# A change to a kernel

A Trainium2 kernel in raw Bass. Each change is traced through the code before it is run; then its result is given, and at the end why.

## The inputs

The reference program's inputs, by name, type and shape:

~~~text
L0_attn_x: float32 [2, 1024, 128]
L0_attn_Wq: float32 [128, 128]
L0_attn_bq: float32 [128]
L0_attn_Wk: float32 [128, 128]
L0_attn_bk: float32 [128]
L0_attn_Wv: float32 [128, 128]
L0_attn_bv: float32 [128]
L0_attn_Wa: float32 [16, 128]
L0_attn_ba: float32 [16]
L0_attn_Wb: float32 [16, 128]
L0_attn_bb: float32 [16]
L0_attn_conv_q: float32 [128, 1, 4]
L0_attn_conv_k: float32 [128, 1, 4]
L0_attn_conv_v: float32 [128, 1, 4]
L0_attn_Wo: float32 [128, 128]
L0_attn_bo: float32 [128]
L0_ffn_w_gate: float32 [352, 128]
L0_ffn_w_up: float32 [352, 128]
L0_ffn_w_down: float32 [128, 352]
L1_attn_Wqkv: float32 [128, 384]
L1_attn_bqkv: float32 [384]
L1_attn_Wproj: float32 [128, 128]
L1_attn_bproj: float32 [128]
L1_ffn_gate_w: float32 [128, 8]
L1_ffn_sh_gate: float32 [128, 256]
L1_ffn_sh_up: float32 [128, 256]
L1_ffn_sh_down: float32 [256, 128]
L1_ffn_rt_gate: float32 [8, 128, 256]
L1_ffn_rt_up: float32 [8, 128, 256]
L1_ffn_rt_down: float32 [8, 256, 128]
~~~

## The kernel

This version passes the check below. Parts that the changes do not touch are left out, as marked.

~~~python
import concourse.bass as bass
from concourse import mybir
from contextlib import ExitStack
F32 = mybir.dt.float32
BF16 = mybir.dt.bfloat16
I32 = mybir.dt.int32
ALU = mybir.AluOpType
ACT = mybir.ActivationFunctionType
AX = mybir.AxisListType
BATCH, SEQ, D = 2, 1024, 128
TOKENS = BATCH * SEQ
P = 128
TILES = TOKENS // P
BANK = 512
# ... lines 15 to 24 left out
def wait(eng, sem, value):
    if not isinstance(value, int) or value > 0:
        eng.wait_ge(sem, value)
class Chain:
    def __init__(self, eng, sem):
        self.eng, self.sem, self.n = eng, sem, 0
    def mark(self, instruction):
        instruction.then_inc(self.sem, 1)
        self.n += 1
        return self.n
    def link(self, instruction):
        self.mark(instruction)
        self.eng.wait_ge(self.sem, self.n)
class Kernel:
    def __init__(self, nc, ctx):
        self.nc, self.ctx, self.stage = nc, ctx, 0
# ... lines 41 to 43 left out
        self.s_ident = self.sem("s_ident")
# ... lines 45 to 47 left out
    def sb(self, name, shape, dt=F32, ctx=None):
        return (ctx or self.ctx).enter_context(self.nc.sbuf_tensor(name, shape, dt))
    def ps(self, name, shape, dt=F32, ctx=None):
        return (ctx or self.ctx).enter_context(self.nc.psum_tensor(name, shape, dt))
    def sem(self, name):
        if self.stage_sems is None:
            return self.ctx.enter_context(self.nc.semaphore(name))
        self.stage_sems.append(self.nc.alloc_semaphore(name=name))
        return self.stage_sems[-1]
# ... lines 57 to 66 left out
class Norm:
    def __init__(self, k, tag, ctx, xn=None):
# ... lines 69 to 76 left out
        self.s_var = k.sem(f"s_var{tag}")
        self.s_half = k.sem(f"s_half{tag}")
        self.s_rstd = k.sem(f"s_rstd{tag}")
        self.s_xn = k.sem(f"s_xn{tag}")
    def on_vector_stats(self, ch):
# ... lines 82 to 91 left out
        nc.vector.tensor_scalar(self.var[:, :], tmp[:, 4, :], 1.0 / D, LN_EPS, ALU.mult, ALU.add).then_inc(self.s_var, 1)
# ... lines 93 to 98 left out
    def on_vector_apply(self, dve, at=0, count=TILES):
# ... lines 100 to 103 left out
class Quant:
# ... lines 105 to 117 left out
    def on_vector(self, ch, src, slot, s_y):
# ... lines 119 to 125 left out
        nc.vector.scalar_tensor_tensor(self.y[:, slot, :], xs, ONE_BELOW, magic, ALU.mult, ALU.add).then_inc(s_y, 1)
# ... lines 127 to 131 left out
class Prepare:
    WIDTH = 6 * D + FF
    def __init__(self, k, a, rows_drams, delta, gu, ctx):
        self.k, self.nc, self.a, self.rows_drams, self.delta = k, k.nc, a, rows_drams, delta
# ... lines 136 to 140 left out
        (self.s_x, self.s_w, self.s_zero, self.s_cleared, self.s_dve, self.s_y, self.s_round, self.s_wq, self.s_tp, self.s_ready) = (
            k.sem(n) for n in ("s_x", "s_w", "s_zeroed", "s_cleared", "s_wdve", "s_wy", "s_wround", "s_wq", "s_wtp", "s_wready"))
    def on_sync(self, sp):
        raw, a = self.raw, self.a
        sp.dma_start(raw[:, 6 * D:], a["w_down"]).then_inc(self.s_w, 16)
        for m, w in enumerate((a["w_gate"], a["w_up"])):
            sp.dma_start(raw[:, (3 * m) * D:(3 * m + 2) * D].rearrange("p (t c) -> p t c", t=2),
                         w[0:2 * P, :].rearrange("(t p) c -> p t c", p=P)).then_inc(self.s_w, 16)
            sp.dma_start(raw[0:FF - 2 * P, (3 * m + 2) * D:(3 * m + 3) * D], w[2 * P:FF, :]).then_inc(self.s_w, 16)
# ... lines 150 to 155 left out
        sp.wait_ge(self.delta.s_w, 16 * self.delta.LOADS)
# ... lines 157 to 169 left out
    def on_vector(self, dve):
        nc, ch = self.nc, Chain(dve, self.s_dve)
# ... lines 172 to 175 left out
        dve.wait_ge(self.s_w, 5 * 16)
        self.q.on_vector(ch, self.raw[:, :], 0, self.s_y)
        dve.wait_ge(self.s_x, 16)
    def on_tensor(self, pe):
# ... lines 180 to 187 left out
        ins.then_inc(self.s_tp, 1)
    def on_scalar(self, act):
        nc, k = self.nc, self.k
        act.wait_ge(self.s_tp, 1)
# ... lines 192 to 195 left out
def fp4_ffn(k, tag, a, rows_drams=None, moe=None, delta=None):
    nc = k.nc
    PAIRS = TILES // 2
# ... lines 199 to 201 left out
    with ExitStack() as ctx:
# ... lines 203 to 214 left out
        tp = k.ps(f"htp{tag}", [P, 2, BANK], ctx=ctx)
# ... lines 216 to 218 left out
        (s_ldve, s_xdve, s_xy, s_xround, s_xq, s_xtp, s_xqT, s_gu, s_silu, s_h, s_hdve, s_hy, s_hround, s_hq, s_tp, s_hqT,
         s_yd, s_res) = (k.sem(f"{n}{tag}") for n in names)
        with nc.Block() as block:
# ... lines 222 to 230 left out
            def _(dve):
# ... lines 232 to 242 left out
                def residual(j):
                    dve.wait_ge(s_yd, j + 1)
                    xs = k.x[:, 2 * j:2 * j + 2, :].rearrange("p t c -> p (t c)")
                    nc.vector.scalar_tensor_tensor(xs, y[:, j % 2, 0:2 * D], 0.5, xs, ALU.mult, ALU.add).then_inc(s_res, 1)
# ... lines 247 to 264 left out
            def _(pool):
# ... lines 266 to 271 left out
                def finish_h(j):
# ... lines 273 to 275 left out
                    wait(pool, s_tp, j)
# ... lines 277 to 289 left out
            def _(pe):
# ... lines 291 to 305 left out
                def turn_h(j):
# ... lines 307 to 309 left out
                    for s in range(2):
                        for t, (o, n) in enumerate(KT):
                            ins = nc.tensor.transpose(tp[0:n, s, t * P:(t + 1) * P], hq[:, s, o:o + n], k.ident[:, :])
                    ins.then_inc(s_tp, 1)
# ... lines 314 to 330 left out
                for j in range(PAIRS):
                    if j + 2 < PAIRS:
# ... lines 333 to 338 left out
            def _(act):
                def columns(g):
                    act.wait_ge(s_xtp, g + 1)
                    nc.scalar.copy(xqT[:, g * XTILES * P:(g + 1) * XTILES * P], tp[:, g % 2, :]).then_inc(s_xqT, 1)
                def gate(j):
                    act.wait_ge(s_gu, j + 1)
                    wait(act, s_h, j)
                    nc.scalar.activation(silu[:, :, :], gu[:, :, 0, 0:FF], ACT.Silu).then_inc(s_silu, 1)
                def hidden_columns(j):
                    act.wait_ge(s_tp, j + 1)
                    wait(act, s_yd, j)
                    nc.scalar.copy(hqT[:, :, 0:2, :].rearrange("p s t c -> p s (t c)"), tp[:, :, 0:2 * P])
                    nc.scalar.copy(hqT[0:KT[2][1], :, 2, :], tp[0:KT[2][1], :, 2 * P:3 * P]).then_inc(s_hqT, 1)
# ... lines 352 to 355 left out
                gate(0)
                columns(2)
                gate(1)
                for j in range(PAIRS):
                    if j + 2 < PAIRS:
                        gate(j + 2)
# ... lines 362 to 367 left out
CHUNK = 32
CHUNKS = SEQ // CHUNK
NC = BATCH * CHUNKS
PAIRS = CHUNK // 2
NORM_EPS = 1e-6
class Delta:
    def __init__(self, k, ctx):
        self.k, self.nc = k, k.nc
        self.same_head = k.sb("same_head", [P, P], ctx=ctx)
        self.channel = k.sb("channel", [P, DH], ctx=ctx)
        self.ones = k.sb("ones", [P, P], ctx=ctx)
        self.pick = k.sb("pick", [P, DH, P], ctx=ctx)
        self.place = k.sb("place", [P, DH, P], ctx=ctx)
        self.wT = k.sb("d_wT", [P, 3, P], ctx=ctx)
        self.gT = k.sb("d_gT", [P, 2, HEADS], ctx=ctx)
        self.bias = k.sb("d_bias", [P, 5], ctx=ctx)
# ... lines 384 to 389 stand in the diff
    def on_sync(self, sp, w):
        for m, name in enumerate("qkv"):
            sp.dma_start(self.wT[:, m, :], w[f"w{name}T"]).then_inc(self.s_w, 16)
            sp.dma_start(self.bias[:, m:m + 1], w[f"b{name}"]).then_inc(self.s_w, 16)
            sp.dma_start(self.taps[:, m, :], w[f"conv_{name}"]).then_inc(self.s_w, 16)
        for m, name in enumerate("ab"):
            sp.dma_start(self.gT[:, m, :], w[f"w{name}T"]).then_inc(self.s_w, 16)
            sp.dma_start(self.bias[:, 3 + m:4 + m], w[f"b{name}"]).then_inc(self.s_w, 16)
        sp.dma_start(self.woT[:, :], w["woT"]).then_inc(self.s_w, 16)
        sp.dma_start(self.bo[:, :], w["bo"].to_broadcast([P, P])).then_inc(self.s_w, 16)
    def on_gpsimd(self, pool):
        nc = self.nc
        nc.gpsimd.memset(self.ones[:, :], 1.0).then_inc(self.s_mask, 1)
# ... lines 403 to 405 left out
        nc.gpsimd.affine_select(out=heads(self.same_head), in_=heads(self.ones), compare_op=ALU.is_ge, fill=0.0, base=0,
# ... lines 407 to 410 left out
    def on_vector(self, dve):
# ... lines 412 to 414 left out
        nc.vector.tensor_reduce(self.channel[:, :], k.ident[:, :].rearrange("p (h e) -> p e h", e=DH), AX.X,
                                ALU.add).then_inc(self.s_maskv, 1)
# ... lines 417 to 421 left out
def delta_attention(k, delta):
    with ExitStack() as ctx:
        qT = k.sb("qT", [P, CHUNK, NC], ctx=ctx)
        kT = k.sb("kT", [P, CHUNK, NC], ctx=ctx)
        decay = k.sb("decay", [P, CHUNK, NC], ctx=ctx)
        nab = k.sb("nab", [P, CHUNK, NC], ctx=ctx)
        bv = k.sb("bv", [P, CHUNK, NC], ctx=ctx)
        delta_front(k, delta, qT, kT, decay, nab, bv)
        with ExitStack() as inner:
            hist = k.sb("hist", [P, 2, PAIRS, DH, NC], ctx=inner)
            qa = k.sb("qa", [P, PAIRS, NC], ctx=inner)
            s1 = k.sb("s1", [P, 2, PAIRS, NC], ctx=inner)
            delta_scan(k, delta, hist, qT, kT, decay, nab, bv, qa, s1)
            z = k.ps("z", [P, TOKENS], ctx=inner)
            first = k.sb("first", [P, PAIRS, DH, NC], ctx=inner)
            qw = k.sb("qw", [P, PAIRS, NC], ctx=inner)
            zT = k.sb("zT", [P, CHUNK, NC], ctx=inner)
            za = k.sb("za", [P, PAIRS, NC], ctx=inner)
            zw = k.sb("zw", [P, PAIRS, NC], ctx=inner)
            delta_starts(k, delta, hist, first, qT, qa, nab, bv, decay, s1, qw, z, zT, za, zw)
            delta_out(k, delta, hist, first, z, kT, decay, s1, qw, zT, za, zw, bv, nab)
def delta_front(k, delta, qT, kT, decay, nab, bv):
    nc = k.nc
    PAD = SEQ + TAPS
    LEAD = TAPS // 2
    NB = TOKENS // BANK
    PERB = BANK // CHUNK
    PER_SEQ = SEQ // BANK
    GROUP = BANK // P
    Q, K, V = 0, 1, 2
    PROJECTED = [(m, c) for m in (K, Q, V) for c in range(NB)]
    BETA, DECAY = 3 * NB, 4 * NB
    def by_step(ap, c):
        return ap[:, :, c * PERB:(c + 1) * PERB].rearrange("p t n -> p n t")
    def by_chunk(ap):
        return ap.rearrange("p (n t) -> p n t", t=CHUNK)
    with ExitStack() as ctx:
        ln = Norm(k, "_d", ctx)
        xnT = k.sb("xnT_d", [P, TOKENS], ctx=ctx)
        gwide = k.sb("d_gwide", [P, 2, P], ctx=ctx)
        diag = k.sb("d_diag", [P, TAPS, P], ctx=ctx)
        pad = k.sb("pad", [P, 3, BATCH, PAD], ctx=ctx)
# ... lines 464 to 482 stand in the diff
                ln.on_gpsimd(pool)
                nc.gpsimd.memset(pad[:, :, :, 0:LEAD], 0.0)
                nc.gpsimd.memset(pad[:, :, :, LEAD + SEQ:PAD], 0.0).then_inc(s_pad, 1)
                for j in range(TAPS):
                    nc.gpsimd.tensor_scalar(diag[:, j, :], k.ident[:, :], delta.taps[:, V, j:j + 1], None, ALU.mult).then_inc(s_diag, 1)
                nc.gpsimd.tensor_copy(from_row[:, :, :], k.ident[0:TILES, 0:TILES].unsqueeze(2).to_broadcast([TILES, TILES, P]))
                nc.gpsimd.memset(to_row[:, :, :], 0.0).then_inc(s_sel, 1)
                pool.wait_ge(s_sel, 1)
                nc.gpsimd.memset(to_row[:, :, :].rearrange("p a b -> p (a b)")[:, ::TILES + 1], 1.0).then_inc(s_sel, 1)
                for m in range(2):
                    nc.gpsimd.tensor_copy(gwide[:, m, :].rearrange("p (h d) -> p h d", d=DH),
                                          delta.gT[:, m, :].unsqueeze(2).to_broadcast([P, HEADS, DH])).then_inc(s_g, 1)
            @block.tensor
            def _(pe):
                def turn(g):
                    wait(pe, s_xT, g - 1)
                    for t in range(GROUP * g, GROUP * (g + 1)):
                        pe.wait_ge(ln.s_xn, t + 1)
                        ins = nc.tensor.transpose(tp[:, g % 2, (t % GROUP) * P:(t % GROUP + 1) * P], ln.xn[:, t, :], k.ident[:, :])
                    ins.then_inc(s_tp, 1)
                def project(n):
                    m, c = PROJECTED[n]
                    wait(pe, s_xT, c + 1)
                    wait(pe, s_used, n - 3)
                    nc.tensor.matmul(ps[:, n % 4, :], delta.wT[:, m, :], xnT[:, c * BANK:(c + 1) * BANK],
                                     start=True, stop=True).then_inc(s_pj, 1)
                def gates(first, m):
                    for c in range(NB):
                        n = first + c
                        pe.wait_ge(s_used, n - 3)
                        nc.tensor.matmul(ps[:, n % 4, :], gwide[:, m, :], xnT[:, c * BANK:(c + 1) * BANK],
                                         start=True, stop=True).then_inc(s_pj, 1)
                def value_conv(c):
                    b, o = c // PER_SEQ, c % PER_SEQ * BANK
                    pe.wait_ge(s_used, 2 * NB + PER_SEQ * (b + 1))
                    wait(pe, s_value, c - 1)
                    for j in range(TAPS):
                        ins = nc.tensor.matmul(cv[:, c % 2, :], diag[:, j, :], pad[:, V, b, o + j:o + j + BANK],
                                               start=(j == 0), stop=(j == TAPS - 1))
                    ins.then_inc(s_cvv, 1)
                def key_sums():
# ... lines 524 to 530 stand in the diff
                    pe.wait_ge(s_inv, 1)
                    wait(pe, s_fin, c - 1)
                    for s in range(GROUP * c, GROUP * (c + 1)):
# ... lines 534 to 546 stand in the diff
                project(0)
                turn(2)
                project(1)
                turn(3)
                for n in range(2, 3 * NB):
                    project(n)
                pe.wait_ge(s_diag, TAPS)
                value_conv(0)
                value_conv(1)
                pe.wait_ge(s_g, 2)
                gates(BETA, 1)
                value_conv(2)
                value_conv(3)
# ... lines 560 to 570 stand in the diff
                    act.wait_ge(s_tp, g + 1)
                    nc.scalar.copy(xnT[:, g * BANK:(g + 1) * BANK], tp[:, g % 2, :]).then_inc(s_xT, 1)
                def projected(n):
                    m, c = PROJECTED[n]
                    b, o = c // PER_SEQ, c % PER_SEQ * BANK
                    act.wait_ge(s_pj, n + 1)
                    nc.scalar.activation(pad[:, m, b, LEAD + o:LEAD + o + BANK], ps[:, n % 4, :], ACT.Silu,
                                         bias=delta.bias[:, m:m + 1]).then_inc(s_used, 1)
                def key(b):
                    at = slice(b * SEQ, (b + 1) * SEQ)
# ... lines 581 to 598 stand in the diff
                act.preload_act_table(ACT.Silu)
                act.wait_ge(s_pad, 1)
                columns(0)
                columns(1)
                projected(0)
                columns(2)
                projected(1)
                columns(3)
                for n in range(2, 3 * NB):
                    projected(n)
                key(0)
                value(0)
                value(1)
# ... lines 612 to 634 stand in the diff
                def tap(m, b, j):
                    dst, src, by = conv[:, m, b, :], pad[:, m, b, j:j + SEQ], delta.taps[:, m, j:j + 1]
                    if j == 0:
                        ins = nc.vector.tensor_scalar(dst, src, by, None, ALU.mult)
                    else:
                        ins = nc.vector.scalar_tensor_tensor(dst, src, by, dst, ALU.mult, ALU.add)
                    if j < TAPS - 1:
                        ch.link(ins)
                    else:
                        ins.then_inc(s_cvk if m == K else s_cvq, 1)
                def taps(m, b, at):
                    if at[0] == 0:
                        dve.wait_ge(s_used, (0 if m == K else NB) + PER_SEQ * (b + 1))
                    for j in at:
                        tap(m, b, j)
                ln.on_vector_stats(Chain(dve, s_ldve))
                ln.on_vector_apply(dve)
                dve.wait_ge(ln.s_xn, TILES)
                nc.vector.tensor_tensor(k.x[:, :, :], k.x[:, :, :], delta.bo[:, :].unsqueeze(1).to_broadcast([P, TILES, D]), ALU.add)
                dve.wait_ge(s_pad, 1)
                every = tuple(range(TAPS))
                taps(K, 0, every)
                taps(K, 1, every)
                taps(Q, 0, every)
                taps(Q, 1, every)
# ... lines 660 to 683 stand in the diff
        outer1 = k.sb("outer1", [P, 2, DH, NC], ctx=ctx)
        decayed = k.sb("decayed", [P, 2, DH, NC], ctx=ctx)
        wt = k.sb("wt", [P, 2, 3, NC], ctx=ctx)
# ... lines 687 to 692 stand in the diff
        outer2_own = k.sb("outer2_own", [P, DH, NC], ctx=ctx)
        s_init, s_key, s_kk, s_cross, s_ga, s_aa, s_ub = (
            k.sem(n) for n in ("s_init", "s_key", "s_kk", "s_cross", "s_ga", "s_aa", "s_ub"))
        s_prod, s_sum, s_u, s_y, s_w, s_o1, s_o2, s_dec, s_added, s_state, s_kept = (
            [k.sem(f"{n}{kind}") for kind in range(2)]
            for n in ("s_prod", "s_sum", "s_u", "s_ga_u", "s_wt", "s_outer1_", "s_outer2_", "s_dec", "s_added", "s_state", "s_kept"))
        def by_pair(ap):
            return ap.rearrange("p (q t) n -> p q t n", t=2)
        def before(kind, p):
# ... lines 702 to 704 left out
        def key(p, t):
            return keys[:, p % 2, :, t]
        def spread(ap):
            return ap.unsqueeze(1).to_broadcast([P, DH, NC])
        with nc.Block() as block:
            @block.gpsimd
            def _(pool):
                def factors(p):
                    nc.gpsimd.tensor_tensor(aa[:, p, :], decay[:, 2 * p, :], decay[:, 2 * p + 1, :], ALU.mult).then_inc(s_aa, 1)
                    nc.gpsimd.tensor_tensor(qa[:, p, :], qT[:, 2 * p, :], decay[:, 2 * p, :], ALU.mult)
# ... lines 715 to 718 left out
                def add_first(kind, p):
                    pool.wait_ge(s_dec[kind], p + 1)
                    pool.wait_ge(s_o1[kind], p + 1)
                    nc.gpsimd.tensor_tensor(decayed[:, kind], decayed[:, kind], outer1[:, kind], ALU.add).then_inc(s_added[kind], 1)
                nc.gpsimd.memset(start[:, OWN], 0.0).then_inc(s_init, 1)
                nc.gpsimd.tensor_copy(start[:, THROUGH], delta.channel[:, :].unsqueeze(2).to_broadcast([P, DH, NC])).then_inc(s_init, 1)
                def join_own(p):
                    pool.wait_ge(s_added[OWN], p + 1)
                    pool.wait_ge(s_o2[OWN], p + 1)
                    nc.gpsimd.tensor_tensor(hist[:, OWN, p], decayed[:, OWN], outer2_own[:, :, :], ALU.add).then_inc(s_state[OWN], 1)
# ... lines 729 to 731 left out
                decays(THROUGH, 0)
                for p in range(PAIRS):
                    add_first(THROUGH, p)
                    decays(OWN, p)
                    if p + 1 < PAIRS:
                        decays(THROUGH, p + 1)
                    if p + 2 < PAIRS:
                        factors(p + 2)
                    add_first(OWN, p)
                    join_own(p)
            @block.scalar
            def _(act):
                nc.scalar.copy(ga[:, :, 1, :], by_pair(decay[:, :, :])[:, :, 1, :]).then_inc(s_ga, 1)
                for p in range(PAIRS):
# ... lines 746 to 751 stand in the diff
                    for half in range(2):
                        for e in range(half * HALF, (half + 1) * HALF):
                            ins = nc.tensor.matmul(keys[:, p % 2, half, :, e % HALF, :], delta.pick[:, e, :], kT[:, 2 * p:2 * p + 2, :],
                                                   start=True, stop=True)
                    ins.then_inc(s_key, 1)
                def add_rows(kind, p):
                    pe.wait_ge(s_prod[kind], p + 1)
                    wait(pe, s_kept[kind], p)
                    for e in range(DH):
                        ins = nc.tensor.matmul(sums[:, kind, 0], k.ident[:, :], prod[:, kind, e // HALF, :, e % HALF, :],
# ... lines 762 to 766 left out
                    ins = nc.tensor.matmul(outer2[:, h], delta.same_head[:, :], kk[:, h * DH:(h + 1) * DH, :], start=True, stop=True)
                ins.then_inc(s_cross, 1)
                expand(1)
                add_rows(THROUGH, 0)
                for p in range(PAIRS):
                    add_rows(OWN, p)
                    if p + 1 < PAIRS:
                        add_rows(THROUGH, p + 1)
                    if p + 2 < PAIRS:
# ... lines 776 to 781 stand in the diff
                    dve.wait_ge(s_key, p + 1)
                    wait(dve, s_state[kind], p)
                    state = before(kind, p).rearrange("p (a e) n -> p a (e n)", e=HALF).unsqueeze(2)
                    nc.vector.tensor_tensor(prod[:, kind].rearrange("p a t e n -> p a t (e n)"), state.to_broadcast([P, 2, 2, HALF * NC]),
                                            keys[:, p % 2].rearrange("p a t e n -> p a t (e n)"), ALU.mult).then_inc(s_prod[kind], 1)
                def weights(kind, p):
                    two = slice(2 * p, 2 * p + 2)
                    dve.wait_ge(s_sum[kind], p + 1)
                    u = sums[:, kind, 1]
                    nc.vector.tensor_tensor(u, sums[:, kind, 0], nab[:, two, :], ALU.mult).then_inc(s_u[kind], 1)
                    dve.wait_ge(s_u[kind], p + 1)
                    if kind == OWN:
                        u = sums[:, kind, 2]
                        nc.vector.tensor_tensor(u, sums[:, kind, 1], bv[:, two, :], ALU.add).then_inc(s_ub, 1)
# ... lines 796 to 799 left out
                    nc.vector.tensor_tensor(wt[:, kind, 2, :], u[:, 1, :], wt[:, kind, 0, :], ALU.add).then_inc(s_w[kind], 1)
                def outers(kind, p):
                    nc.vector.tensor_tensor(halves(outer1[:, kind]), halves(spread(wt[:, kind, 1, :])), key(p, 0),
                                            ALU.mult).then_inc(s_o1[kind], 1)
                    dve.wait_ge(s_w[kind], p + 1)
# ... lines 805 to 808 left out
                def join_through(p):
                    dve.wait_ge(s_o2[THROUGH], p + 1)
                    dve.wait_ge(s_added[THROUGH], p + 1)
                    nc.vector.tensor_tensor(hist[:, THROUGH, p], decayed[:, THROUGH], outer2[:, THROUGH], ALU.add).then_inc(s_state[THROUGH], 1)
                nc.vector.tensor_tensor(kk[:, :, :], by_pair(kT[:, :, :])[:, :, 0, :], by_pair(kT[:, :, :])[:, :, 1, :],
                                        ALU.mult).then_inc(s_kk, 1)
                dve.wait_ge(s_init, 2)
                product(THROUGH, 0)
                dve.wait_ge(s_cross, 1)
                later = by_pair(nab[:, :, :])[:, :, 1, :]
                for h in range(2):
                    at = slice(h * DH, (h + 1) * DH)
                    nc.vector.tensor_tensor(ga[:, at, 0, :], outer2[:, h], later[:, at, :], ALU.mult).then_inc(s_ga, 1)
                dve.wait_ge(s_ga, 3)
                nc.vector.tensor_tensor(later, later, by_pair(decay[:, :, :])[:, :, 0, :], ALU.mult).then_inc(s_ga, 1)
                dve.wait_ge(s_ga, 4)
                for p in range(PAIRS):
                    weights(THROUGH, p)
                    outers(THROUGH, p)
                    product(OWN, p)
                    join_through(p)
                    if p + 1 < PAIRS:
# ... lines 831 to 836 stand in the diff
    PIECES = 4
    PIECE = PAIRS // PIECES
    with ExitStack() as ctx:
        fin = k.sb("fin", [P, 2, 4, BATCH, P], ctx=ctx)
        R = k.sb("R", [P, 2, BATCH, P], ctx=ctx)
        S = k.sb("S", [P, 2, BATCH, P], ctx=ctx)
        psR = k.ps("psR", [P, BATCH, BANK], ctx=ctx)
        psS = k.ps("psS", [P, 2, BANK // P, P], ctx=ctx)
        s_fin, s_chain, s_R, s_T, s_S, s_z, s_piece, s_early = (
            k.sem(n) for n in ("s_fin2", "s_chain", "s_R", "s_T", "s_S", "s_z", "s_piece", "s_early"))
        s_fin = [s_fin, k.sem("s_fin3")]
# ... lines 848 to 851 left out
        with nc.Block() as block:
            @block.gpsimd
            def _(pool):
                def first_weights(piece, step):
                    at = slice(piece * PIECE, (piece + 1) * PIECE)
# ... lines 857 to 862 left out
                    elif step == 2:
                        pool.wait_ge(s_piece, 2 * piece + 1)
                        nc.gpsimd.tensor_tensor(own, own, of_first(bv[:, :, :]), ALU.add).then_inc(s_piece, 1)
                    else:
                        pool.wait_ge(s_piece, 2 * piece + 2)
                        nc.gpsimd.tensor_tensor(qw[:, at, :], own, of_first(qT[:, :, :]), ALU.mult)
                nc.gpsimd.memset(R[:, 0, :, :], 0.0).then_inc(s_R, BATCH)
                for c in range(CHUNKS - 1):
                    if c >= 4:
                        pool.wait_ge(s_chain, BATCH * (c - 3))
                    nc.gpsimd.tensor_copy(*spread(0, c)).then_inc(s_fin[0], 1)
# ... lines 874 to 881 left out
            def _(pe):
                def wide(kind, c, b):
                    return fin[:, kind, c % 4, b, :]
                def z_of(c):
                    pe.wait_ge(s_S, c + 1)
                    for b in range(BATCH):
                        o = b * SEQ + c * CHUNK
                        ins = nc.tensor.matmul(z[:, o:o + CHUNK], S[:, c % 2, b, :], qT[:, :, b * CHUNKS + c], start=True, stop=True)
                    ins.then_inc(s_z, 1)
                for c in range(CHUNKS):
                    if c < CHUNKS - 1:
                        pe.wait_ge(s_fin[0], c + 1)
                        pe.wait_ge(s_fin[1], c + 1)
                    for b in range(BATCH):
                        pe.wait_ge(s_R, BATCH * c + b + 1)
                        if c < CHUNKS - 1:
# ... lines 898 to 907 left out
                z_of(CHUNKS - 1)
            @block.vector
            def _(dve):
                def weigh_own(n):
                    p, second = n // 2, n % 2 or n == 2 * LAST
                    state = hist[:, 0, p]
                    to, by = (state, qT[:, 2 * p + 1, :]) if second else (first[:, p + 1], qa[:, p + 1, :])
                    nc.vector.tensor_tensor(to, state, by.unsqueeze(1).to_broadcast([P, DH, NC]), ALU.mult)
# ... lines 916 to 924 left out
                dve.wait_ge(s_fin[0], CHUNKS - 1)
                weigh_own(2 * LAST)
            @block.scalar
            def _(act):
                def transition(c):
                    if c >= 4:
                        act.wait_ge(s_chain, BATCH * (c - 3))
                    nc.scalar.copy(*spread(1, c)).then_inc(s_fin[1], 1)
                transition(0)
                transition(1)
                for c in range(CHUNKS):
# ... lines 936 to 941 left out
                    if c - CHUNKS // 2 - 3 in EARLY_Z:
                        act.wait_ge(s_z, CHUNKS // 2)
                        nc.scalar.copy(*z_group(z, zT, c - CHUNKS // 2 - 3)).then_inc(s_early, 1)
def z_group(z, zT, c):
    at = slice(c * BANK // CHUNK, (c + 1) * BANK // CHUNK)
    return (zT[:, :, at].rearrange("p t n -> p n t"), z[:, c * BANK:(c + 1) * BANK].rearrange("p (n t) -> p n t", t=CHUNK))
def z_scaled(pool, k, zT, za, zw, decay, w1, c):
    at = slice(c * BANK // CHUNK, (c + 1) * BANK // CHUNK)
# ... lines 950 to 954 left out
def delta_out(k, delta, hist, first, z, kT, decay, w1, qw, zT, za, zw, oT, spare):
    nc = k.nc
    NB = TOKENS // BANK
    PERB = BANK // CHUNK
# ... lines 959 to 963 left out
    with ExitStack() as ctx:
        ps = k.ps("out_ps", [P, NB, 2, PAIRS, PERB], ctx=ctx)
        through = k.sb("through", [P, 2, LAST, DH, PERB], ctx=ctx)
        extra = spare[:, 0:8, :].rearrange("p t n -> p (t n)").rearrange("p (a q n) -> p a q n", a=2, q=PAIRS)
        s_z, s_za, s_first, s_weighed, s_ready, s_dots, s_extra, s_o, s_copied, s_y = (
            k.sem(n) for n in ("s_zcopied", "s_za", "s_first", "s_weighed", "s_ready", "s_dots", "s_extra", "s_o", "s_ocopied", "s_y"))
# ... lines 970 to 974 left out
        with nc.Block() as block:
# ... lines 976 to 982 left out
            def _(pe):
# ... lines 984 to 991 left out
                def dots(c):
                    to = z[:, c * BANK:c * BANK + BANK // 2]
                    nc.tensor.matmul(to, delta.same_head[:, :], qw[:, :, columns(c)], start=True, stop=False)
                    nc.tensor.matmul(to, delta.same_head[:, :], zw[:, :, columns(c)], start=False, stop=True).then_inc(s_dots, 1)
                def add_extra(n):
                    c = ORDER[n]
                    pe.wait_ge(s_extra, n + 1)
                    nc.tensor.matmul(ps[:, c, 0], k.ident[:, :], extra[:, n % 2], start=False, stop=True).then_inc(s_o, 1)
# ... lines 1000 to 1022 left out
            def _(dve):
                for n, c in enumerate(ORDER):
# ... lines 1025 to 1032 left out
                    nc.vector.tensor_tensor(late, late, spread(by_pair(zT[:, :, :])[:, :, 1, at], PAIRS), ALU.mult).then_inc(s_weighed, 1)
                    if n >= 1:
                        nc.vector.tensor_tensor(first[:, 1:, :, at], first[:, 1:, :, at], through[:, n % 2], ALU.add)
                        dve.wait_ge(s_weighed, n + 1)
                        nc.vector.tensor_tensor(hist[:, 0, :, :, at], hist[:, 0, :, :, at], late, ALU.add).then_inc(s_ready, 1)
                    dve.wait_ge(s_dots, n + 1)
                    dots = z[:, c * BANK:c * BANK + BANK // 2].rearrange("p (q n) -> p q n", n=PERB)
                    nc.vector.tensor_tensor(extra[:, n % 2], dots, by_pair(kT[:, :, :])[:, :, 0, at], ALU.mult).then_inc(s_first, 1)
                    dve.wait_ge(s_first, 2 * n + 2)
                    nc.vector.tensor_tensor(extra[:, n % 2, 0], extra[:, n % 2, 0], za[:, 0, at], ALU.add).then_inc(s_extra, 1)
# ... lines 1043 to 1048 left out
            def _(act):
                for c in LATE_Z:
                    nc.scalar.copy(*z_group(z, zT, c)).then_inc(s_z, 1)
                for n, c in enumerate(ORDER):
                    act.wait_ge(s_o, n + 1)
                    to = oT[:, c * BANK:(c + 1) * BANK].rearrange("p (n q t) -> p t q n", t=2, q=PAIRS)
# ... lines 1055 to 1059 left out
class Moe:
    def __init__(self, k, ctx):
# ... lines 1062 to 1068 left out
        self.ones = k.sb("m_ones", [P, P], ctx=ctx)
# ... lines 1070 to 1073 left out
        self.s_w, self.s_c = k.sem("s_mw"), k.sem("s_mc")
        self.LOADS = 7
    def on_sync(self, k, sp, w):
        sp.dma_start(self.router[:, :], w["gate_w"]).then_inc(self.s_w, 16)
        sp.dma_start(self.shared_gu[:, 0, :], w["sh_gate"]).then_inc(self.s_w, 16)
        sp.dma_start(self.shared_gu[:, 1, :], w["sh_up"]).then_inc(self.s_w, 16)
        sp.dma_start(self.shared_down[:, :, :], w["sh_down"].rearrange("(t p) c -> p t c", p=P)).then_inc(self.s_w, 16)
        for m, name in enumerate(("rt_gate", "rt_up")):
            sp.dma_start(self.gu[:, :, m * INNER:(m + 1) * INNER], w[name].rearrange("e p i -> p e i")).then_inc(self.s_w, 16)
        sp.dma_start(self.down[:, :, :].rearrange("p e (t c) -> p e t c", c=D),
                     w["rt_down"].rearrange("e (t p) c -> p e t c", p=P)).then_inc(self.s_w, 16)
# ... lines 1085 to 1097 left out
def moe_ffn(k, moe, rows_dram, result_dram, tag, out=None):
    with ExitStack() as ctx:
        which = k.sb(f"which{tag}", [P, SLOTS], I32, ctx=ctx)
        rows = k.sb(f"rows{tag}", [P, SLOTS, WIDE_ROW], ctx=ctx)
        s_rows = [k.sem(f"s_rows{n}{tag}") for n in range(ROW_LOADS)]
# ... lines 1103 to 1108 left out
def moe_front(k, moe, which, rows, rows_dram, s_rows, tag):
    nc = k.nc
    NB = TOKENS // BANK
    GROUP = BANK // P
    ET = [P, EXPERTS, TILES]
    with ExitStack() as ctx:
# ... lines 1115 to 1132 left out
        (s_ndve, s_tp, s_xT, s_lg, s_top, s_score, s_hot, s_cnt, s_dve, s_xs, s_where, s_scattered, s_gu, s_silu, s_h, s_y,
         s_res) = (k.sem(f"{n}{tag}") for n in names)
# ... lines 1135 to 1139 left out
        with nc.Block() as block:
# ... lines 1141 to 1156 left out
            def _(pe):
                def turn(g):
# ... lines 1159 to 1161 left out
                    ins.then_inc(s_tp, 1)
                def route(g):
                    pe.wait_ge(s_xT, g + 1)
# ... lines 1165 to 1192 left out
                pe.wait_ge(moe.s_w, moe.LOADS * 16)
# ... lines 1194 to 1208 left out
            def _(act):
                act.preload_act_table(ACT.Sigmoid)
                for g in range(NB):
                    act.wait_ge(s_tp, g + 1)
                    nc.scalar.copy(xnT[:, g * BANK:(g + 1) * BANK], gu[:, g // 2, g % 2, :]).then_inc(s_xT, 1)
                act.wait_ge(s_top, 1)
                nc.scalar.activation(score[:, :], top[:, :], ACT.Sigmoid).then_inc(s_score, 1)
                for n in range(NB * HALVES):
# ... lines 1217 to 1219 left out
                    nc.scalar.activation(silu[:, n % 2, :], gu[:, n % 2, 0, :], ACT.Silu).then_inc(s_silu, 1)
            @block.vector
            def _(dve):
                ch = Chain(dve, s_dve)
# ... lines 1224 to 1228 left out
                def residual(c):
                    dve.wait_ge(s_y, c + 1)
                    xr = k.x[:, GROUP * c:GROUP * (c + 1), :].rearrange("p t c -> p (t c)")
                    nc.vector.scalar_tensor_tensor(xr, y[:, c % 2, :], 0.5, xr, ALU.mult, ALU.add).then_inc(s_res, 1)
                def chosen_expert():
                    dve.wait_ge(s_lg, NB)
# ... lines 1235 to 1280 left out
def moe_routed(k, moe, which, rows, result_dram, s_rows, tag, out):
    nc = k.nc
    with ExitStack() as ctx:
# ... lines 1284 to 1294 left out
        s_added, s_tx, s_xT, s_gu, s_silu, s_h, s_th, s_hT, s_y, s_res, s_stored, s_out = (k.sem(f"{n}{tag}") for n in names)
        s_back = [k.sem(f"s_back{n}{tag}") for n in range(4)]
        with nc.Block() as block:
            @block.sync
            def _(sp):
                sp.wait_ge(s_stored, 16 * SLOTS)
                for g in range(4):
                    sp.dma_start(back[:, 4 * g:4 * g + 4, :], result_dram[4 * g * P:4 * (g + 1) * P, :].rearrange("(t p) c -> p t c", p=P)
                                 ).then_inc(s_back[g], 16)
# ... lines 1304 to 1310 left out
            def _(pe):
                def to_columns(j):
                    pe.wait_ge(s_rows[j // ROW_PART], 16)
                    if j >= 2:
                        pe.wait_ge(s_xT, j - 1)
                    nc.tensor.transpose(tpx[:, j % 2, 0:P], rows[:, j, 0:D], k.ident[:, :]).then_inc(s_tx, 1)
                def gate_up(j):
                    pe.wait_ge(s_xT, j + 1)
# ... lines 1319 to 1354 left out
            def _(act):
                def columns(j):
# ... lines 1357 to 1359 left out
                    nc.scalar.copy(rowsT[:, j % 2, :], tpx[:, j % 2, 0:P]).then_inc(s_xT, 1)
# ... lines 1361 to 1367 left out
                for j in range(SLOTS):
# ... lines 1369 to 1371 left out
                    nc.scalar.activation(silu[:, j % 2, :], gu[:, j % 2, 0:INNER], ACT.Silu).then_inc(s_silu, 1)
# ... lines 1373 to 1376 left out
            def _(dve):
# ... lines 1378 to 1389 left out
                for g in range(4):
                    dve.wait_ge(s_back[g], 16)
                    xr = k.x[:, 4 * g:4 * g + 4, :].rearrange("p t c -> p (t c)")
                    nc.vector.scalar_tensor_tensor(xr, back[:, 4 * g:4 * g + 4, :].rearrange("p t c -> p (t c)"), 0.5, xr,
                                                   ALU.mult, ALU.add).then_inc(s_added, 1)
# ... lines 1395 to 1404 left out
PARTS = 3
# ... lines 1406 to 1434 left out
    at, out = 0, []
# ... lines 1436 to 1466 left out
def causal_attention(k, w, parts_dram, tag="_c"):
    nc = k.nc
    NB = TOKENS // BANK
# ... lines 1470 to 1472 left out
    with ExitStack() as ctx:
        QA = k.sb("QA", [P, HEADS, SEQ], BF16, ctx=ctx)
        KA = k.sb("KA", [P, HEADS, SEQ], BF16, ctx=ctx)
        V = k.sb("V", [P, BATCH, QT, HEADS, DH + 1], ctx=ctx)
        wqkv = k.sb("c_wqkv", [P, 3 * D], ctx=ctx)
        wp = k.sb("c_wp", [P, D], ctx=ctx)
        bias = k.sb("c_bias", [P, 2], ctx=ctx)
# ... lines 1480 to 1494 left out
        ones = k.sb("c_ones", [PARTS, SEQ], BF16, ctx=ctx)
# ... lines 1496 to 1502 left out
        bank = k.ps("c_bank", [P, 8, BANK], ctx=ctx)
        ln = Norm(k, tag, ctx)
        O, tm = bank[:, 6, :], bank[:, 7, :].bitcast(BF16)
        (s_w, s_ldve, s_t, s_xT, s_qk, s_hi, s_rest, s_mid, s_lo, s_v, s_vcopy, s_set, s_fill, s_bias, s_ones, s_fresh) = (
            k.sem(n) for n in ("s_cw", "s_cldve", "s_ct", "s_cxT", "s_qk", "s_hi", "s_rest", "s_mid", "s_lo", "s_v",
                               "s_vcopy", "s_cset", "s_cfill", "s_cbias", "s_cones", "s_cfresh"))
        s_out = [k.sem(f"s_parts{r}") for r in range(RING)]
        s_gat = [k.sem(f"s_gather{g}") for g in range(len(GROUPS))]
        (s_mx, s_nm, s_neg, s_split, s_ms, s_tm, s_tme, s_row, s_st, s_pt, s_mk, s_av, s_ot, s_den, s_rec, s_bc, s_yn,
         s_y) = (
            k.sem(n) for n in ("s_mx", "s_nm", "s_neg", "s_split", "s_ms", "s_tm", "s_tme", "s_row", "s_st", "s_pt",
                               "s_mk", "s_av", "s_ot", "s_den", "s_crec", "s_bc", "s_yn", "s_cy"))
        s_yt = [k.sem("s_yt0"), k.sem("s_yt1")]
# ... lines 1516 to 1522 left out
        with nc.Block() as block:
            @block.sync
            def _(sp):
                sp.dma_start(wqkv[:, :], w["wqkv"]).then_inc(s_w, 16)
                for m in range(2):
                    sp.dma_start(bias[:, m:m + 1], w["bqkv"][m * D:(m + 1) * D].rearrange("(p a) -> p a", a=1)).then_inc(s_w, 16)
                sp.dma_start(wide[:, 0, :], w["bqkv"][2 * D:].rearrange("(a n) -> a n", a=1).to_broadcast([P, D])).then_inc(s_w, 16)
                sp.dma_start(wide[:, 1, :], w["bproj"].rearrange("(a n) -> a n", a=1).to_broadcast([P, D])).then_inc(s_w, 16)
                sp.dma_start(wp[:, :], w["wproj"]).then_inc(s_w, 16)
                sp.wait_ge(s_ones, 1)
                for b in range(BATCH):
                    o = HALFP * b + MAXROW
                    sp.dma_start(KA[o:o + PARTS, :, :], ones[:, :].unsqueeze(1).to_broadcast([PARTS, HEADS, SEQ])).then_inc(s_fill, 16)
# ... lines 1536 to 1578 left out
            def _(pool):
                nc.gpsimd.memset(ones[:, :], 1.0).then_inc(s_ones, 1)
# ... lines 1581 to 1607 left out
                def add_bias():
                    pool.wait_ge(s_w, 6 * 16)
                    pool.wait_ge(ln.s_xn, TILES)
                    nc.gpsimd.tensor_tensor(k.x[:, :, :], k.x[:, :, :], wide[:, 1, :].unsqueeze(1).to_broadcast([P, TILES, D]),
                                            ALU.add).then_inc(s_bias, 1)
                def split(h):
# ... lines 1614 to 1621 left out
                    nc.gpsimd.tensor_tensor(q[:, :, 0, :], nm, z, ALU.add).then_inc(s_split, 1)
# ... lines 1623 to 1625 left out
                    nc.gpsimd.tensor_tensor(q[:, :, 1, :], lf, z, ALU.add).then_inc(s_split, 1)
# ... lines 1627 to 1648 left out
            def _(dve):
# ... lines 1650 to 1655 left out
                for n in range(NQK):
# ... lines 1657 to 1660 left out
                    nc.vector.scalar_tensor_tensor(rest[:, n % RING, :], bank[:, 4 + n % RING, :], bias[:, m:m + 1],
                                                   parts[:, n % RING, 0, :], ALU.add, ALU.subtract).then_inc(s_rest, 1)
# ... lines 1663 to 1666 left out
                for g in range(4):
                    dve.wait_ge(s_v, g + 1)
                    b, j0 = g * 4 // QT, g * 4 % QT
                    nc.vector.tensor_tensor(V[:, b, j0:j0 + 4, :, 0:DH], bank[:, g, :].rearrange("p (j h d) -> p j h d", j=4, d=DH),
                                            wide[:, 0, :].rearrange("p (h d) -> p h d", d=DH).unsqueeze(1).to_broadcast([P, 4, HEADS, DH]),
                                            ALU.add).then_inc(s_vcopy, 1)
# ... lines 1673 to 1687 left out
                nc.vector.reciprocal(rec[:, :], den[:, :]).then_inc(s_rec, 1)
# ... lines 1689 to 1700 left out
            def _(act):
                def columns(c):
                    act.wait_ge(s_t, c + 1)
                    nc.scalar.copy(xnT[:, c * BANK:(c + 1) * BANK], bank[:, c, :]).then_inc(s_xT, 1)
# ... lines 1705 to 1707 left out
                act.wait_ge(s_w, 6 * 16)
                columns(0)
                for n in range(NQK):
# ... lines 1711 to 1715 left out
                    nc.scalar.activation(parts[:, r, 0, :], bank[:, 4 + r, :], ACT.Identity, bias=bias[:, m:m + 1]).then_inc(s_hi, 1)
# ... lines 1717 to 1742 left out
            def _(pe):
# ... lines 1744 to 1749 left out
                def project(c):
                    pe.wait_ge(s_xT, c + 1)
# ... lines 1752 to 1756 left out
                pe.wait_ge(s_w, 6 * 16)
# ... lines 1758 to 1900 left out
~~~

## The check

Each version is built for the chip and then run in the instruction-level simulator with its race detector on. The run must end, and the outputs must be finite and agree with the reference within bounds. A version can fail by a data race, a semaphore race, a deadlock, NaN or inf, wrong values, a read of memory that it has not written, or a refusal by the build. The simulator fills memory that was never written with NaN and refuses most reads of bytes that still belong to an earlier tile.

## Change 1, to the kernel above

~~~diff
--- before.py
+++ after.py
@@ -384,6 +384,7 @@
         self.taps = k.sb("d_taps", [P, 3, TAPS], ctx=ctx)
         self.woT = k.sb("d_woT", [P, P], ctx=ctx)
         self.bo = k.sb("d_bo", [P, P], ctx=ctx)
+        self.q_norm = k.sb("d_q_norm", [P, 2, TILES], ctx=ctx)
         self.q_scale = k.sb("d_q_scale", [P, TILES], ctx=ctx)
         self.s_mask, self.s_maskv, self.s_w = k.sem("s_mask"), k.sem("s_maskv"), k.sem("s_dw")
         self.LOADS = 15
@@ -464,19 +465,18 @@
         conv = k.sb("conv", [P, 2, BATCH, SEQ], ctx=ctx)
         keys = k.sb("d_keys", [P, TOKENS], ctx=ctx)
         values = k.sb("d_values", [P, TOKENS], ctx=ctx)
-        sq = k.sb("sq", [P, 2, TOKENS], ctx=ctx)
+        sq = k.sb("sq", [P, TOKENS], ctx=ctx)
         beta = k.sb("beta", [P, TOKENS], ctx=ctx)
         to_row = k.sb("to_row", [P, TILES, TILES], ctx=ctx)
         from_row = k.sb("from_row", [TILES, TILES, P], ctx=ctx)
         norm = k.sb("norm", [TILES, 3, P], ctx=ctx)
-        q_norm = k.sb("q_norm", [P, 2, TILES], ctx=ctx)
         ps = k.ps("proj", [P, 4, BANK], ctx=ctx)
         tp = k.ps("dtp", [P, 2, BANK], ctx=ctx)
         cv = k.ps("d_cv", [P, 2, BANK], ctx=ctx)
-        (s_ldve, s_tp, s_xT, s_bo, s_pad, s_sel, s_g, s_diag, s_pj, s_used, s_dve, s_cvk, s_cvq, s_key, s_sqk, s_sqq, s_cvv, s_value, s_ss, s_rt,
-         s_inv, s_back, s_fin, s_qs, s_qrt, s_query) = (k.sem(n) for n in (
+        (s_ldve, s_tp, s_xT, s_bo, s_pad, s_sel, s_g, s_diag, s_pj, s_used, s_dve, s_cvk, s_cvq, s_key, s_sqk, s_cvv, s_value, s_ss, s_rt,
+         s_inv, s_back, s_fin) = (k.sem(n) for n in (
              "s_dldve", "s_dtp", "s_dxT", "s_dbo", "s_dpad", "s_sel", "s_dg", "s_diag", "s_dpj", "s_used", "s_ddve", "s_cvk", "s_cvq", "s_dkey",
-             "s_sqk", "s_sqq", "s_cvv", "s_value", "s_ss", "s_rt", "s_inv", "s_back", "s_dfin", "s_qs", "s_qrt", "s_query"))
+             "s_sqk", "s_cvv", "s_value", "s_ss", "s_rt", "s_inv", "s_back", "s_dfin"))
         with nc.Block() as block:
             @block.gpsimd
             def _(pool):
@@ -524,7 +524,7 @@
                     pe.wait_ge(s_value, NB - 1)
                     for s in range(TILES):
                         pe.wait_ge(s_sqk, s // (TILES // BATCH) + 1)
-                        ins = nc.tensor.matmul(cv[0:TILES, 0, 0:P], to_row[:, s, :], sq[:, K, s * P:(s + 1) * P],
+                        ins = nc.tensor.matmul(cv[0:TILES, 0, 0:P], to_row[:, s, :], sq[:, s * P:(s + 1) * P],
                                                start=(s == 0), stop=(s == TILES - 1))
                     ins.then_inc(s_ss, 1)
                 def key_factors(c):
@@ -534,13 +534,6 @@
                         ins = nc.tensor.matmul(tp[:, c % 2, (s % GROUP) * P:(s % GROUP + 1) * P], from_row[:, s, :], norm[:, 2, :],
                                                start=True, stop=True)
                     ins.then_inc(s_back, 1)
-                def query_sums():
-                    pe.wait_ge(s_value, NB)
-                    for t in range(TILES):
-                        b, n = t // (TILES // BATCH), t % (TILES // BATCH)
-                        pe.wait_ge(s_sqq, b + 1)
-                        ins = nc.tensor.matmul(cv[:, 1, t:t + 1], sq[:, Q, t * P:(t + 1) * P], delta.ones[:, 0:1], start=True, stop=True)
-                    ins.then_inc(s_qs, 1)
                 keep_busy(k, ps[:, 3, :], 5)
                 turn(0)
                 turn(1)
@@ -560,11 +553,8 @@
                 pe.wait_ge(s_sel, 2)
                 key_sums()
                 gates(DECAY, 0)
-                key_factors(0)
-                key_factors(1)
-                query_sums()
-                key_factors(2)
-                key_factors(3)
+                for c in range(NB):
+                    key_factors(c)
             @block.scalar
             def _(act):
                 def columns(g):
@@ -581,18 +571,14 @@
                     act.wait_ge(s_cvk, b + 1)
                     nc.scalar.activation(keys[:, at], conv[:, K, b, :], ACT.Silu).then_inc(s_key, 1)
                     act.wait_ge(s_key, b + 1)
-                    nc.scalar.square(sq[:, K, at], keys[:, at]).then_inc(s_sqk, 1)
+                    nc.scalar.square(sq[:, at], keys[:, at]).then_inc(s_sqk, 1)
                 def value(c):
                     act.wait_ge(s_cvv, c + 1)
                     nc.scalar.activation(values[:, c * BANK:(c + 1) * BANK], cv[:, c % 2, :], ACT.Silu).then_inc(s_value, 1)
                 def query(b):
                     act.wait_ge(s_cvq, b + 1)
                     to = qT[:, :, b * CHUNKS:(b + 1) * CHUNKS].rearrange("p t n -> p n t")
-                    nc.scalar.activation(to, by_chunk(conv[:, Q, b, :]), ACT.Silu).then_inc(s_query, 1)
-                def query_squares(b):
-                    act.wait_ge(s_query, b + 1)
-                    at = slice(b * SEQ, (b + 1) * SEQ)
-                    nc.scalar.square(by_chunk(sq[:, Q, at]), qT[:, :, b * CHUNKS:(b + 1) * CHUNKS].rearrange("p t n -> p n t")).then_inc(s_sqq, 1)
+                    nc.scalar.activation(to, by_chunk(conv[:, Q, b, :]), ACT.Silu)
                 def gate(n, to, bias):
                     act.wait_ge(s_pj, n + 1)
                     nc.scalar.activation(to, by_chunk(ps[:, n % 4, :]), ACT.Sigmoid, bias=bias).then_inc(s_used, 1)
@@ -612,23 +598,16 @@
                 key(1)
                 value(2)
                 value(3)
-                act.preload_act_table(ACT.Sigmoid)
-                for c in range(NB):
-                    gate(BETA + c, by_chunk(beta[:, c * BANK:(c + 1) * BANK]), delta.bias[:, 4:5])
+                query(0)
                 act.preload_act_table(ACT.Sqrt)
                 act.wait_ge(s_ss, 1)
                 nc.scalar.activation(norm[:, 0, :], cv[0:TILES, 0, 0:P], ACT.Sqrt).then_inc(s_rt, 1)
                 act.preload_act_table(ACT.Sigmoid)
                 for c in range(NB):
+                    gate(BETA + c, by_chunk(beta[:, c * BANK:(c + 1) * BANK]), delta.bias[:, 4:5])
+                for c in range(NB):
                     gate(DECAY + c, by_step(decay, c), delta.bias[:, 3:4])
-                act.preload_act_table(ACT.Silu)
-                for b in range(BATCH):
-                    query(b)
-                for b in range(BATCH):
-                    query_squares(b)
-                act.preload_act_table(ACT.Sqrt)
-                act.wait_ge(s_qs, 1)
-                nc.scalar.activation(q_norm[:, 0, :], cv[:, 1, 0:TILES], ACT.Sqrt).then_inc(s_qrt, 1)
+                query(1)
             @block.vector
             def _(dve):
                 ch = Chain(dve, s_dve)
@@ -660,24 +639,22 @@
                 dve.wait_ge(s_rt, 1)
                 ch.link(nc.vector.tensor_scalar(norm[:, 1, :], norm[:, 0, :], NORM_EPS, None, ALU.add))
                 nc.vector.reciprocal(norm[:, 2, :], norm[:, 1, :]).then_inc(s_inv, 1)
+                for c in range(NB):
+                    dve.wait_ge(s_back, c + 1)
+                    nc.vector.tensor_tensor(by_step(kT, c), by_chunk(keys[:, c * BANK:(c + 1) * BANK]), by_chunk(tp[:, c % 2, :]),
+                                            ALU.mult).then_inc(s_fin, 1)
                 dve.wait_ge(s_used, BETA + NB)
                 dve.wait_ge(s_value, NB)
                 nc.vector.tensor_tensor(bv[:, :, :], beta[:, :].rearrange("p (n t) -> p t n", t=CHUNK),
                                         values[:, :].rearrange("p (n t) -> p t n", t=CHUNK), ALU.mult)
-                for c in range(NB):
-                    dve.wait_ge(s_back, c + 1)
-                    nc.vector.tensor_tensor(by_step(kT, c), by_chunk(keys[:, c * BANK:(c + 1) * BANK]), by_chunk(tp[:, c % 2, :]),
-                                            ALU.mult).then_inc(s_fin, 1)
                 dve.wait_ge(s_used, DECAY + NB)
                 nc.vector.scalar_tensor_tensor(nab[:, :, :], decay[:, :, :], -1.0, beta[:, :].rearrange("p (n t) -> p t n", t=CHUNK),
                                                ALU.mult, ALU.mult)
-                dve.wait_ge(s_qrt, 1)
-                ch.link(nc.vector.tensor_scalar(q_norm[:, 1, :], q_norm[:, 0, :], NORM_EPS, None, ALU.add))
-                nc.vector.reciprocal(delta.q_scale[:, :], q_norm[:, 1, :])
 def delta_scan(k, delta, hist, qT, kT, decay, nab, bv, qa, s1):
     nc = k.nc
     HALF = DH // 2
     OWN, THROUGH = 0, 1
+    NSQ = 8
     with ExitStack() as ctx:
         start = k.sb("start_state", [P, 2, DH, NC], ctx=ctx)
         prod = k.sb("prod", [P, 2, 2, 2, HALF, NC], ctx=ctx)
@@ -687,6 +664,9 @@
         aa = k.sb("aa", [P, PAIRS, NC], ctx=ctx)
         ga = k.sb("ga", [P, PAIRS, 2, NC], ctx=ctx)
         kk = k.sb("kk", [P, PAIRS, NC], ctx=ctx)
+        squares = k.sb("q_squares", [P, TOKENS], ctx=ctx)
+        s_square, s_qsum, s_qroot, s_qn = (k.sem(n) for n in ("s_square", "s_qsum", "s_qroot", "s_qn"))
+        query_sums = lambda ps: ps[:, THROUGH, 3].rearrange("p t n -> p (t n)")[:, 0:TILES]
         keys = k.ps("keys", [P, 2, 2, 2, HALF, NC], ctx=ctx)
         sums = k.ps("sums2", [P, 2, BANK // P, 2, NC], ctx=ctx)
         outer2 = k.ps("outer2", [P, 2, DH, NC], ctx=ctx)
@@ -746,6 +726,13 @@
                     for kind in (THROUGH, OWN):
                         act.wait_ge(s_w[kind], p + 1)
                         nc.scalar.copy(s1[:, kind, p, :], sums[:, kind, 0, 0, :]).then_inc(s_kept[kind], 1)
+                    if p < NSQ:
+                        at = slice(p * CHUNKS * BATCH // NSQ, (p + 1) * CHUNKS * BATCH // NSQ)
+                        nc.scalar.square(squares[:, :].rearrange("p (n t) -> p n t", t=CHUNK)[:, at, :],
+                                         qT[:, :, at].rearrange("p t n -> p n t")).then_inc(s_square, 1)
+                act.preload_act_table(ACT.Sqrt)
+                act.wait_ge(s_qsum, 1)
+                nc.scalar.activation(delta.q_norm[:, 0, :], query_sums(sums), ACT.Sqrt).then_inc(s_qroot, 1)
             @block.tensor
             def _(pe):
                 def expand(p):
@@ -776,6 +763,12 @@
                         pe.wait_ge(s_o2[THROUGH], p + 1)
                         pe.wait_ge(s_o2[OWN], p + 1)
                         expand(p + 2)
+                pe.wait_ge(s_square, NSQ)
+                pe.wait_ge(s_w[THROUGH], PAIRS)
+                pe.wait_ge(s_kept[THROUGH], PAIRS)
+                for t in range(TILES):
+                    ins = nc.tensor.matmul(query_sums(sums)[:, t:t + 1], squares[:, t * P:(t + 1) * P], delta.ones[:, 0:1], start=True, stop=True)
+                ins.then_inc(s_qsum, 1)
             @block.vector
             def _(dve):
                 def product(kind, p):
@@ -831,6 +824,10 @@
                         product(THROUGH, p + 1)
                     weights(OWN, p)
                     outers(OWN, p)
+                dve.wait_ge(s_qroot, 1)
+                nc.vector.tensor_scalar(delta.q_norm[:, 1, :], delta.q_norm[:, 0, :], NORM_EPS, None, ALU.add).then_inc(s_qn, 1)
+                dve.wait_ge(s_qn, 1)
+                nc.vector.reciprocal(delta.q_scale[:, :], delta.q_norm[:, 1, :])
 def delta_starts(k, delta, hist, first, qT, qa, nab, bv, decay, s1, qw, z, zT, za, zw):
     nc = k.nc
     LAST = PAIRS - 1
~~~

### Trace

1. Hunks in order.
   - `Delta.__init__`: adds `self.q_norm` [P, 2, TILES].
   - `delta_front` allocations: `sq` shrinks to [P, TOKENS], the local `q_norm` goes, and `s_sqq`, `s_qs`, `s_qrt`, `s_query` go.
   - PE front: `key_sums` re-indexes `sq`; `query_sums` is removed; `key_factors` runs in a plain loop.
   - ACT front: `query(0)` moves before the key square root, the BETA gates move after it, `query(1)` goes last, and the query squares and root are removed.
   - DVE front: the kT products move before `bv`; the q_scale tail is removed.
   - `delta_scan` allocations: `NSQ`, `squares`, four semaphores, and `query_sums`, a view of `sums[:, THROUGH, 3]`.
   - ACT scan: eight squares and a Sqrt. PE scan: 16 matmuls. DVE scan: add and reciprocal into `q_scale`.

2. Names and counts in the front. The tuple now runs `s_ldve` to `s_fin`: 10 through `s_used`, 19 through `s_rt`, 22 in all. The strings run `s_dldve` to `s_dfin`: also 22, position by position. The printed users of `sq` are `key_sums` and `key(b)`, and both use the 2-D form.

3. Does the new front order form a cycle? NB=4, BETA=12, DECAY=16.
   - PE `gates(BETA,1)`, n=12..15, waits `s_used` 9..12. The 12 projections supply these, all before `key(0)` on ACT.
   - `value_conv(2)` needs `s_used` 12 and `s_value` 1; `value_conv(3)` needs `s_value` 2.
   - `key_sums` needs `s_value` 3 and `s_sqk` 2. ACT gives these through `key(1)` and `value(2)`, with no BETA gate required.
   - ACT `query(0)` waits `s_cvq` 1. DVE issues `taps(Q, 0, every)` before its `s_rt` wait.
   - ACT waits `s_ss` 1, which PE has sent before reaching `gates(DECAY,0)`. Those matmuls, n=16..19, wait `s_used` 13..16, which the BETA gates supply. The BETA gates need only `s_pj` 13..16, already sent.
   - `key_factors` then needs `s_inv`, from DVE after `s_rt`. For c=2 and 3 it needs `s_fin` 1 and 2, and the DVE loop now sits right after `s_inv`.
   - `query(1)` waits `s_cvq` 2, from taps that precede everything. The chain is acyclic.

4. Front banks. `key_sums` writes `cv` bank 0 after `s_value` 3, so value(2)'s read of bank 0 is complete; value(3) reads bank 1. The ACT root reads bank 0 after `s_ss`. The removed `query_sums` was the only later user of `cv` bank 1. For `ps`, BETA n=12 sits in bank 0 and DECAY n=16 reuses it only at `s_used` 13, after the gate for n=12 has read it. On `tp`, `key_factors(2)` reuses bank 0 at `s_fin` 1.

5. Removed waits and moved reads. `bv` keeps its waits `s_used` 16 and `s_value` 4. `s_used` climbs only through projected, then BETA, then DECAY, all on ACT in that order, so 16 still means beta is complete. `nab` waits 20. `qT` no longer has an increment; its readers sit in the next stage, so they depend on the end of the `nc.Block()`. The `bv` and `nab` instructions end the same block with no increment and are likewise read next stage. The Block's own code is not printed.

6. Activation tables. `query(1)` runs Silu after Sigmoid was preloaded. Would it use a wrong table? The Trainium skill (ScalarE: Activation LUTs) says that a compiler pass puts a load before each activation needing one. That costs time, not values.

7. Squares in the scan. CHUNKS*BATCH = 64, so `at` is 8 chunks: p=0 gives 0:8, p=3 gives 24:32, p=7 gives 56:64. Output and input are both [P, 8, 32]. Chunk n covers columns 32n..32n+31 of `squares`, and n = b*32 + c, so columns are tokens in order. All 2048 columns are written. PE waits `s_square` 8, exactly the full count, before the first read. `qT` is only read by the printed scan code (`qa` product, squares).

8. The PSUM slice. DH=8 makes `keys` 4 banks, `sums` 2*4*2*64*4 = 4096 B or 2 banks, and `outer2` 2 banks: eight in total, and nothing new is allocated. `sums[:, THROUGH, 3]` is bytes 1536..2047 of the THROUGH bank, and columns 0:16 fit. Each matmul has K=128, M=128, N=1, giving [128, 1] fp32. Each `start=True` clears written-bits over the bank but not data, so earlier columns survive. No open group is harmed, because `add_rows(THROUGH, 15)` is already consumed.

9. Can DVE or ACT still be in that bank? DVE's last THROUGH access is in `weights(THROUGH, 15)`, ending with `.then_inc(s_w[kind], 1)`, which reads `u[:, 1, :]`; PE waits `s_w[THROUGH]` 16. ACT's last read is the `s1` copy; PE waits `s_kept[THROUGH]` 16. `weights(OWN, 15)` and ACT's OWN copy use the other bank. `join_through` and `outers` use `outer2` and `keys`. Lines 762 to 766 and 796 to 799 are left out; whatever they do to slot 3 is not visible. PE writes would precede in program order, and the Trainium skill (PSUM) says matmul writes land in issue order.

10. Liveness of the scan tail. ACT finishes its loop using `s_w` 16 of both kinds, which need only `add_rows`, already issued by PE. PE's tail then has its counts and sends `s_qsum`. ACT reads and sends `s_qroot`. DVE, past `outers(OWN, 15)`, proceeds. Inside the loop a square delays only the next `s_kept`, and depends on nothing but `qT`.

11. The DVE tail. The add reads slot 0 after `s_qroot` 1, and the reciprocal waits `s_qn` 1 after its producer, so the same-engine read after write is fenced. `q_scale` is now written at scan end. Printed scan lines never read it; its consumer is not printed. `delta.ones` was set before the front and already fed a matmul there.

12. SBUF. Scan locals: 4096 + 8192 + 4096 + 4096 + 1536 + 4096 + 8192 + 4096 + 8192 (squares) + 2048 = 48640 B. `delta_starts`, beside the same outer tensors, holds `first`, `qw`, `zT`, `za`, `zw` (53248 B) plus `fin`, `R`, `S` (12288 B): 65536 B. The scan therefore stays below a stage that already fits. `delta.q_norm` adds 128 B to every stage in which `Delta` is allocated; the left-out allocations prevent a full total. The front shrinks by 8 KiB.

13. Weighing. The reordered waits are satisfiable, the semaphore counts match, and each new read follows its writer. The riskiest new access is the PE write into the THROUGH bank of `sums`, closed by `pe.wait_ge(s_w[THROUGH], PAIRS)` and `pe.wait_ge(s_kept[THROUGH], PAIRS)`. What remains is the 128 B growth and the unseen reader of `q_scale`. The forecast is a pass.

Verdict before the run: it passes the check (chance of passing: 88 in 100).

### Result

The version passed the check.

## Why change 1 passed

A near version failed with a data race:

~~~text
PsumBankConflict: PSUM bank conflict (core 0): PE WRITE(sums2) and the earlier Activation READ(sums2) both use PSUM bank 5, partitions 0-31, and nothing orders them: the earlier instruction is Activation instruction #107 and engine PE is only synchronized with Activation instructions through #106.
Prior Instruction I-1493 : ACT TensorCopy wait:S[s_wt1]>=16 out=[dt.float32@s1_set+1984:[[2048, 128], [1, 64]]] in=[dt.float32@sums2_set+512:[[1024, 128], [1, 64]]]  update:S[s_kept1]++1
[cut]
~~~

From that version to this one:

~~~diff
--- before.py
+++ after.py
@@ -766,4 +766,5 @@
                 pe.wait_ge(s_square, NSQ)
                 pe.wait_ge(s_w[THROUGH], PAIRS)
+                pe.wait_ge(s_kept[THROUGH], PAIRS)
                 for t in range(TILES):
                     ins = nc.tensor.matmul(query_sums(sums)[:, t:t + 1], squares[:, t * P:(t + 1) * P], delta.ones[:, 0:1], start=True, stop=True)
~~~

The riskiest place is the reuse of a free slot in the THROUGH bank of `sums` at the end of `delta_scan`. PE writes `query_sums(sums)`, slot 3. ACT's last copy reads slot 0 with `nc.scalar.copy(s1[:, kind, p, :], sums[:, kind, 0, 0, :])`. The bytes differ, but the bank is the same.

`pe.wait_ge(s_w[THROUGH], PAIRS)` proves only that DVE finished its weights. The ACT copy waits on that same count, so the count does not order the copy before the PE write. `pe.wait_ge(s_kept[THROUGH], PAIRS)` is met only by the sixteenth THROUGH copy's own increment, so it orders the read before the write.

The near version lacks exactly that line. Its message names the pair: the PE write of `sums2`, and the Activation read at `sums2_set+512` that waits `S[s_wt1]>=16` and updates `s_kept1`, both in bank 5. PE knew of Activation only through #106, and the copy is #107.

The deciding rule stands in the message and in the Trainium skill on PSUM: two engines must be ordered per bank and 32-partition quadrant, not per address. Within the loop, `wait(pe, s_kept[kind], p)` in `add_rows` already gave this protection. What the near version would do on a chip was not run.

The trace in hindsight. The forecast was right, and step 9 decided it by closing both the DVE and the ACT access to the bank. Two side claims are false. Step 4: "the only later user of `cv` bank 1" is wrong, since the removed Sqrt into `q_norm` also read `cv[:, 1, 0:TILES]`, and value(3) still reads that bank. Step 10: "which need only `add_rows`" is wrong, since DVE reaches `weights(OWN, 15)` after `join_through(15)`, which waits `s_o2[THROUGH]` and `s_added[THROUGH]`; these need the Pool too, and no cycle results. The 48640 B and 65536 B sums recount correctly. Steps 5, 9, 11 and 12 leaned on left-out lines; the result settles, for the simulator and build, the unseen `q_scale` reader, the Block end and the space.

To carry over. When a change places a new matmul output in an unused slot of a live PSUM bank, list every other engine's last access to that bank in the 32-partition quadrants that the output touches, whatever the bytes, and check that PE is ordered after each, as here by waiting on a count that cannot be reached until that access has completed, not on the one that released it.
